# A change to a kernel

A Trainium2 kernel in raw Bass. Each change is traced through the code before it is run; then its result is given, and at the end why.

## The inputs

From the reference program:

~~~python
kernel_name = 'mk_conv_seq_d4_conv_nchw256_r4_f172ab'
~~~

The reference program's inputs, by name, type and shape:

~~~text
x: float32 [8, 64, 16, 16]
L0_conv_Wq: float32 [8, 64]
L0_conv_bq: float32 [8]
L0_conv_Wk: float32 [8, 64]
L0_conv_bk: float32 [8]
L0_conv_Wv: float32 [32, 64]
L0_conv_bv: float32 [32]
L0_conv_Wo: float32 [64, 32]
L0_conv_bo: float32 [64]
L0_conv_gamma: float32 [1]
L1_conv_Wq: float32 [8, 64]
L1_conv_bq: float32 [8]
L1_conv_Wk: float32 [8, 64]
L1_conv_bk: float32 [8]
L1_conv_Wv: float32 [64, 64]
L1_conv_bv: float32 [64]
L2_conv_gamma0: float32 [64]
L2_conv_beta0: float32 [64]
L2_conv_w0: float32 [64, 64, 3, 3]
L2_conv_gamma1: float32 [64]
L2_conv_beta1: float32 [64]
L2_conv_w1: float32 [64, 64, 3, 3]
L3_conv_weight: float32 [4, 4, 16]
L3_conv_bias: float32 [4, 16]
~~~

## The kernel

This version passes the check below.

~~~python
from contextlib import ExitStack
import concourse.bass as bass
import numpy as np
from concourse import mybir
F32 = mybir.dt.float32
F16 = mybir.dt.float16
BF16 = mybir.dt.bfloat16
U32 = mybir.dt.uint32
ALU = mybir.AluOpType
ACT = mybir.ActivationFunctionType
AX = mybir.AxisListType
P = 128
B, C, H, W = 8, 64, 16, 16
G = 2
PAIRS = B // G
N = H * W
CH = N // P
FREE = PAIRS * N
LAYERS = 2
ITERS = LAYERS * PAIRS
CQ = C // 8
CV = C // 2
PARTS = ((0, 0), (0, 1), (1, 0), (1, 1), (0, 2), (2, 0), (1, 2), (2, 1))
SPLIT = 3
DEPTH = 4
TAPS = 9
WP = W + 2
IMG = (H + 2) * WP
HALF = 512
Q = 4
CJ = C // Q
NTOT = B * N
BN_EPS = 1e-5
WARM = (4, 15, 2, 14, 3, 15)
WARM_START = (8, 4, 4, 4)
WARM_ATTENTION = 4
FP16_ROOM = 128.0
(P_BQ0, P_BK0, P_BQ1, P_BK1, P_GAMMA, P_BO, P_BV0, P_BV1, P_BNG0, P_BNB0, P_BNG1, P_BNB1,
 P_BIAS3, P_MQ1, P_MQ2, P_MK1, P_MK2) = range(17)
P_W3 = 17
P_COLS = P_W3 + Q * Q
K_ID = 0
K_MH = K_ID + P
K_FIRST = K_MH + 1
K_AVG = K_FIRST
K_DIF = K_AVG + P
K_REP = K_DIF + P
K_ONES = K_REP + Q * P
K_MASKJ = K_ONES + P
K_MASKF = K_MASKJ + C
K_HOT = K_MASKF + P
K_EPSN = K_HOT + Q
K_COLS = K_EPSN + C + 1
SHIFTS = SPLIT * G * CH
A_Q0, A_K0, A_V0, A_O0, A_Q1, A_K1, A_V1 = (P * n for n in range(7))
A_COLS = 7 * P
def constants():
    part = np.arange(P)
    same_c = part[:, None] % C == part[None, :] % C
    same_g = part[:, None] // C == part[None, :] // C
    k = np.zeros((P, K_COLS), np.float32)
    k[:, K_ID:K_ID + P] = np.eye(P)
    k[:, K_AVG:K_AVG + P] = 0.5 * same_c
    k[:, K_DIF:K_DIF + P] = np.where(same_c, np.where(same_g, 0.5, -0.5), 0)
    for q in range(Q):
        k[:C, K_REP + q * P:K_REP + (q + 1) * P] = (
            (part[:C, None] // CJ == q) & (part[:C, None] % CJ == part[None, :] % CJ))
    k[:, K_ONES:K_ONES + P] = 1.0 / (P * C * TAPS)
    k[:, K_MASKJ:K_MASKJ + C] = part[:, None] % CJ == part[None, :C] % CJ
    k[:, K_MASKF:K_MASKF + P] = same_g & (part[:, None] % CJ == part[None, :] % CJ)
    k[:, K_HOT:K_HOT + Q] = (part[:, None] % C) // CJ == np.arange(Q)
    k[:C, K_EPSN:K_EPSN + C] = BN_EPS * NTOT * np.eye(C)
    k[:, K_MH] = -0.5
    return k
def selectors():
    rows = np.arange(SHIFTS)[:, None, None] % (G * CH)
    return np.broadcast_to(rows == np.arange(G * CH)[None, :, None], (SHIFTS, G * CH, P)).astype(np.float32)
def build(nc, x, attn_w, params, consts, select, conv_w, out):
    with ExitStack() as ctx:
        def sb(name, shape, dt=F32):
            return ctx.enter_context(nc.sbuf_tensor(name, shape, dt))
        def sem(name):
            return ctx.enter_context(nc.semaphore(name))
        xs = [sb(f"x{n}", [P, FREE]) for n in range(LAYERS + 1)]
        aw = sb("aw", [P, A_COLS])
        prm = sb("prm", [P, P_COLS])
        kst = sb("kst", [P, K_COLS])
        sel = sb("sel", [SHIFTS, G * CH, P])
        cw = [sb(f"cw{n}", [P, TAPS, C]) for n in range(2)]
        wv0 = sb("wv0", [P, P])
        const0 = sb("const0", [P, 1])
        proj = sb("proj", [P, 2, 2, N])
        cut1 = sb("cut1", [P, 2, N], BF16)
        rest = sb("rest", [P, 2, N])
        cut2 = sb("cut2", [P, 2, N], BF16)
        qk = sb("qk", [P, DEPTH, 2, N], BF16)
        vt = sb("vt", [P, 2, CH, P])
        negmax = sb("negmax", [P, 2, G * CH])
        junk = sb("junk", [P, G * CH, N], BF16)
        total = sb("total", [P, 2, G * CH])
        lntot = sb("lntot", [P, 2, G * CH])
        shift = sb("shift", [P, G * CH])
        shift_r = sb("shift_r", [P, G * CH])
        shift_p = sb("shift_p", [P, 2, SPLIT, G * CH], BF16)
        shift_t = sb("shift_t", [SHIFTS, 2, P], BF16)
        sel16 = sb("sel16", [SHIFTS, G * CH, P], BF16)
        probs = sb("probs", [P, 2, G, CH, N])
        ident16 = sb("ident16", [P, P], BF16)
        stats = [sb(f"stats{n}", [P, 6 * k]) for n, k in ((0, PAIRS), (1, PAIRS), (2, 1))]
        mv = [sb(f"mv{n}", [P, 2]) for n in range(3)]
        comb = [sb(f"comb{n}", [P, 3]) for n in range(2)]
        pre = sb("pre", [P, 1])
        var = [sb(f"var{n}", [P, 1]) for n in range(2)]
        rstd = [sb(f"rstd{n}", [P, 1]) for n in range(2)]
        bn_s = [sb(f"bn_s{n}", [P, 1]) for n in range(2)]
        bn_b = [sb(f"bn_b{n}", [P, 1]) for n in range(2)]
        bn_t = [sb(f"bn_t{n}", [P, 8]) for n in range(2)]
        sign = [sb(f"sign{n}", [P, TAPS, C]) for n in range(2)]
        taps = [sb(f"taps{n}", [P, TAPS, C], BF16) for n in range(2)]
        wabs = [sb(f"wabs{n}", [P, 1]) for n in range(2)]
        emean = sb("emean", [P, 2])
        act32 = sb("act32", [P, FREE])
        conv_in = [[sb(f"conv_in{n}{g}", [P, PAIRS, H + 2, WP], F16) for g in range(G)] for n in range(2)]
        xc = sb("xc", [P, FREE])
        yc = sb("yc", [P, FREE])
        warm = sb("warm", [P, HALF], BF16)
        yt = sb("yt", [P, FREE // P, G, C + 1])
        gmask = sb("gmask", [C, Q, CJ])
        cov = sb("cov", [C, Q + 1])
        dmean = sb("dmean", [P, 1])
        means = sb("means", [P, Q])
        dd = sb("dd", [P, Q, Q])
        own = sb("own", [P, Q])
        bias3 = sb("bias3", [P, 1])
        tt = sb("tt", [P, Q, 2 * Q])
        upd = sb("upd", [P, Q, 2 * Q])
        inv = sb("inv", [P, Q - 1])
        dpiv = sb("dpiv", [P, 1])
        piv = sb("piv", [P, 1])
        prod = sb("prod", [P, Q, Q])
        coef = sb("coef", [P, Q])
        placed = sb("placed", [P, G, Q, CJ])
        final_w = sb("final_w", [P, G, Q, CJ])
        res = sb("res", [P, FREE])
        banks = [ctx.enter_context(nc.psum_tensor(f"bank{n}", [P, HALF], F32)) for n in range(8)]
        pb_qk, pb_v, pb_pv = banks[0], banks[1], banks[3]
        pb_shift = pb_v[:].bitcast(BF16)[:, 4 * P:5 * P]
        pb_s, pb_t = [banks[n] for n in (2, 4, 5)], banks[6:8]
        pb_conv = [[banks[n] for n in ns] for ns in ((0, 1, 4, 5), (6, 7, 2, 0))]
        pb_small = banks[3]
        pb_e = banks[2]
        pb_yt = banks[4:6]
        pb_gram = banks[1]
        pb_out = pb_conv[1]
        pb_warm = banks[6]
        E_COL = HALF // 2
        R_COL = 8
        D_COL = R_COL + Q * (Q + 1)
        x_in = [sem(f"x_in{n}") for n in range(PAIRS)]
        qk0_in, vo0_in, aw1_in = sem("qk0_in"), sem("vo0_in"), sem("aw1_in")
        prm_in, id_in, sel_in, kst_in = sem("prm_in"), sem("id_in"), sem("sel_in"), sem("kst_in")
        cw_in = [sem(f"cw_in{n}") for n in range(2)]
        pads_set = sem("pads_set")
        wv0_mm, wv0_set, const0_set = sem("wv0_mm"), sem("wv0_set"), sem("const0_set")
        qk_mm, qk_out = sem("qk_mm"), sem("qk_out")
        v_mm, v_out = sem("v_mm"), sem("v_out")
        s_mm, max_out = sem("s_mm"), sem("max_out")
        parts_out = sem("parts_out")
        total_out, ln_out, shift_out = sem("total_out"), sem("ln_out"), sem("shift_out")
        rows_mm, rows_out = sem("rows_mm"), sem("rows_out")
        id16_set, sel_set = sem("id16_set"), sem("sel_set")
        pow2_out = sem("pow2_out")
        cut_out, rest_out = sem("cut_out"), sem("rest_out")
        t_mm, exp_out = sem("t_mm"), sem("exp_out")
        pv_mm, x_out = sem("pv_mm"), sem("x_out")
        dve_step, w3_set = sem("dve_step"), sem("w3_set")
        sign_out, taps_out = sem("sign_out"), sem("taps_out")
        wabs_out, e_out = sem("wabs_out"), sem("e_out")
        bn_v = sem("bn_v")
        comb_mm = sem("comb_mm")
        var_out, rstd_out, bn_out = sem("var_out"), sem("rstd_out"), sem("bn_out")
        act_out, hi0_out, hi1_out, lo_out = sem("act_out"), sem("hi0_out"), sem("hi1_out"), sem("lo_out")
        conv_mm = sem("conv_mm")
        yc_out = sem("yc_out")
        yt_mm, yt_out = sem("yt_mm"), sem("yt_out")
        gram_mm, cov_out, rep_mm = sem("gram_mm"), sem("cov_out"), sem("rep_mm")
        piv_in, piv_out = sem("piv_in"), sem("piv_out")
        fw_out, fin_mm, stored = sem("fw_out"), sem("fin_mm"), sem("stored")
        bias_mm, bias_out = sem("bias_mm"), sem("bias_out")
        res_act, res_dve = sem("res_act"), sem("res_dve")
        ones_set, dmean_out, warm_set = sem("ones_set"), sem("dmean_out"), sem("warm_set")
        block = ctx.enter_context(nc.Block())
        def x_of(i):
            lay, b = divmod(i, PAIRS)
            return xs[lay][:, b * N:(b + 1) * N]
        def wait_x(eng, i):
            if i < PAIRS:
                eng.wait_ge(x_in[i], 16)
            else:
                eng.wait_ge(x_out, i - PAIRS + 1)
        def lanes(g):
            return slice(g * C, (g + 1) * C)
        def quarter(q):
            return slice(q * N, (q + 1) * N)
        def padded(t, rows, q):
            return t[rows, q, 1:H + 1, 1:W + 1]
        def img(ap):
            return ap.rearrange("p (r w) -> p r w", r=H)
        @block.sync
        def _(sp):
            sp.dma_start(xs[0][:, quarter(0)], x[:, quarter(0)]).then_inc(x_in[0], 16)
            sp.dma_start(prm[:], params).then_inc(prm_in, 16)
            for b in range(1, PAIRS):
                sp.dma_start(xs[0][:, quarter(b)], x[:, quarter(b)]).then_inc(x_in[b], 16)
            for n in range(2):
                sp.dma_start(cw[n][:], conv_w[n].rearrange("p (t c) -> p t c", t=TAPS)).then_inc(cw_in[n], 16)
            for k in range(PAIRS):
                sp.wait_ge((res_act, res_dve)[k % 2], k // 2 + 1)
                sp.dma_start(out[:, quarter(k)], res[:, quarter(k)]).then_inc(stored, 16)
            sp.wait_ge(stored, 16 * PAIRS)
        @block.gpsimd
        def _(pool):
            zeroed = [t[:].rearrange("p b r w -> p (b r w)").bitcast(U32) for t in conv_in[0] + conv_in[1]]
            nc.gpsimd.memset(yt[:, :, :, C:C + 1], 1.0).then_inc(ones_set, 1)
            for i in range(ITERS):
                pool.wait_ge(cut_out, 2 * i + 2)
                if i >= 1:
                    pool.wait_ge(parts_out, i)
                nc.gpsimd.tensor_tensor(rest[:], proj[:, i % 2], cut1[:], ALU.subtract).then_inc(rest_out, 1)
                if i < len(zeroed):
                    nc.gpsimd.memset(zeroed[i], 0).then_inc(pads_set, 1)
                if i in (4, 5):
                    n = i - 4
                    pool.wait_ge(sign_out, n + 1)
                    pool.wait_ge(pow2_out, n + 1)
                    nc.gpsimd.tensor_scalar(taps[n][:], sign[n][:], bn_t[n][:, 2:3], 1.0,
                                            ALU.mult, ALU.mult).then_inc(taps_out, 1)
            pool.wait_ge(id_in, 16)
            mh = kst[:, K_MH:K_MH + 1]
            for n in range(2):
                pool.wait_ge(var_out, n + 1)
                nc.gpsimd.tensor_tensor(rstd[n][:], var[n][:], mh, ALU.pow).then_inc(rstd_out, 1)
            pool.wait_ge(piv_in, 1)
            nc.gpsimd.tensor_tensor(piv[:], dpiv[:], mh, ALU.pow).then_inc(piv_out, 1)
        @block.scalar
        def _(act):
            act.dma_start(aw[:, A_Q0:A_V0], attn_w[:, A_Q0:A_V0]).then_inc(qk0_in, 16)
            act.dma_start(aw[:, A_V0:A_Q1], attn_w[:, A_V0:A_Q1]).then_inc(vo0_in, 16)
            act.dma_start(kst[:, 0:K_FIRST], consts[:, 0:K_FIRST]).then_inc(id_in, 16)
            act.dma_start(sel[:], select).then_inc(sel_in, 16)
            act.dma_start(aw[:, A_Q1:], attn_w[:, A_Q1:]).then_inc(aw1_in, 16)
            act.dma_start(kst[:, K_FIRST:], consts[:, K_FIRST:]).then_inc(kst_in, 16)
            nc.scalar.preload_act_table_set("natural_log_exp_and_others")
            act.wait_ge(prm_in, 16)
            def value_weights():
                act.wait_ge(wv0_mm, 1)
                nc.scalar.activation(wv0[:], pb_e[:, 0:P], ACT.Identity,
                                     scale=prm[:, P_GAMMA:P_GAMMA + 1]).then_inc(wv0_set, 1)
            def project_out(i):
                act.wait_ge(qk_mm, i + 1)
                if i >= 2:
                    act.wait_ge(parts_out, i - 1)
                bq, bk = (P_BQ0, P_BK0) if i < PAIRS else (P_BQ1, P_BK1)
                for o, bias in enumerate((bq, bk)):
                    nc.scalar.activation(proj[:, i % 2, o, :], pb_qk[:, o * N:(o + 1) * N], ACT.Identity,
                                         bias=prm[:, bias:bias + 1]).then_inc(qk_out, 1)
            def totals(i, g):
                if i >= 2:
                    act.wait_ge(shift_out, i - 1)
                act.wait_ge(max_out, 2 * i + g + 1)
                for t in range(CH):
                    n = g * CH + t
                    nc.scalar.activation(junk[:, n, :], pb_s[(2 * i + g) % 3][:, t * N:(t + 1) * N], ACT.Exp,
                                         bias=negmax[:, i % 2, n:n + 1],
                                         accum_out=total[:, i % 2, n:n + 1]).then_inc(total_out, 1)
                if g == 1:
                    act.wait_ge(total_out, 4 * i + 4)
                    nc.scalar.activation(lntot[:, i % 2, :], total[:, i % 2, :], ACT.Ln).then_inc(ln_out, 1)
            def exps(i):
                if i >= 2:
                    act.wait_ge(pv_mm, i - 1)
                for g in range(G):
                    act.wait_ge(t_mm, 2 * i + g + 1)
                    nc.scalar.activation(probs[:, i % 2, g], pb_t[g][:].rearrange("p (t n) -> p t n", t=CH),
                                         ACT.Exp).then_inc(exp_out, 1)
            def values_out(i):
                act.wait_ge(v_mm, i + 1)
                if i >= 2:
                    act.wait_ge(pv_mm, i - 1)
                nc.scalar.activation(vt[:, i % 2], pb_v[:, 0:CH * P].rearrange("p (t c) -> p t c", t=CH),
                                     ACT.Identity).then_inc(v_out, 1)
            def shift_rows(i):
                act.wait_ge(rows_mm, i + 1)
                if i >= 2:
                    act.wait_ge(t_mm, 2 * (i - 1))
                nc.scalar.activation(shift_t[:, i % 2, :], pb_shift[0:SHIFTS],
                                     ACT.Identity).then_inc(rows_out, 1)
            for i in range(-3, ITERS):
                if 0 <= i + 1 < ITERS:
                    totals(i + 1, 0)
                if i >= 0:
                    shift_rows(i)
                if 0 <= i + 1 < ITERS:
                    values_out(i + 1)
                if i + 3 < ITERS:
                    project_out(i + 3)
                if i >= 0:
                    exps(i)
                if 0 <= i + 1 < ITERS:
                    totals(i + 1, 1)
                if i == -3:
                    value_weights()
                if i == -1:
                    for n in range(2):
                        act.wait_ge(cw_in[n], 16)
                        nc.scalar.activation(sign[n][:], cw[n][:], ACT.Sign).then_inc(sign_out, 1)
            for n in range(2):
                act.wait_ge(bn_out, n + 1)
                for q in range(PAIRS):
                    src = xs[LAYERS][:, quarter(q)] if n == 0 else pb_conv[0][q][:, 0:N]
                    if n == 1:
                        act.wait_ge(lo_out, 2 * q + 2)
                    nc.scalar.activation(act32[:, quarter(q)], src, ACT.Relu, scale=bn_s[n][:],
                                         bias=bn_b[n][:]).then_inc(act_out, 1)
                    if n == 0 and q == 0:
                        act.wait_ge(pads_set, 4)
                    rows = lanes(1)
                    nc.scalar.activation(padded(conv_in[n][1], rows, q), img(src[rows]), ACT.Relu,
                                         scale=bn_s[n][rows], bias=bn_b[n][rows]).then_inc(hi1_out, 1)
            act.wait_ge(ones_set, 1)
            for q in range(PAIRS):
                act.wait_ge(yt_mm, q + 1)
                nc.scalar.activation(yt[:, 2 * q:2 * q + 2, :, 0:C],
                                     pb_yt[q % 2][:, 0:2 * P].rearrange("p (k g c) -> p k g c", k=2, g=G),
                                     ACT.Identity).then_inc(yt_out, 1)
            act.wait_ge(bias_out, 1)
            for q in range(0, PAIRS, 2):
                act.wait_ge(fin_mm, q + 1)
                nc.scalar.activation(res[:, quarter(q)], pb_out[q][:, 0:N], ACT.Identity,
                                     bias=bias3[:]).then_inc(res_act, 1)
        @block.tensor
        def _(pe):
            mm = nc.tensor.matmul
            ident = kst[:, K_ID:K_ID + P]
            def value_weights():
                pe.wait_ge(vo0_in, 16)
                pe.wait_ge(prm_in, 16)
                mm(pb_e[:, 0:P], aw[0:C, A_V0:A_V0 + P], aw[0:C, A_O0:A_O0 + P], start=True, stop=True)
                mm(pb_e[:, P:P + 1], aw[0:C, A_O0:A_O0 + P], prm[0:C, P_BV0:P_BV0 + 1],
                   start=True, stop=True).then_inc(wv0_mm, 1)
            def keep_warm(count, bank=pb_warm):
                for _ in range(count):
                    mm(bank[:], warm[:, 0:P], warm[:], start=True, stop=True)
            def project(i):
                wait_x(pe, i)
                if i >= 1:
                    pe.wait_ge(qk_out, 2 * i)
                if i in (0, PAIRS):
                    pe.wait_ge(qk0_in if i == 0 else aw1_in, 16)
                q0, k0 = (A_Q0, A_K0) if i < PAIRS else (A_Q1, A_K1)
                mm(pb_qk[:, 0:N], aw[:, q0:q0 + P], x_of(i), start=True, stop=True)
                mm(pb_qk[:, N:2 * N], aw[:, k0:k0 + P], x_of(i), start=True, stop=True).then_inc(qk_mm, 1)
            def values(i):
                if i >= PAIRS:
                    wait_x(pe, i)
                if i >= 1:
                    pe.wait_ge(v_out, i)
                if i >= 2:
                    pe.wait_ge(rows_out, i - 1)
                if i == 0:
                    pe.wait_ge(wv0_set, 1)
                wv = wv0[:] if i < PAIRS else aw[:, A_V1:A_V1 + P]
                for t in range(CH):
                    last = mm(pb_v[:, t * P:(t + 1) * P], x_of(i)[:, t * P:(t + 1) * P], wv,
                              start=True, stop=True)
                last.then_inc(v_mm, 1)
            def scores(i):
                pe.wait_ge(parts_out, i + 1)
                for g in range(G):
                    unit = 2 * i + g
                    if unit >= 3:
                        pe.wait_ge(total_out, CH * (unit - 2))
                    if i == 0 and g == 0:
                        pe.wait_ge(const0_set, 1)
                    rows = slice(C * g, C * (g + 1))
                    for t in range(CH):
                        last = mm(pb_s[unit % 3][:, t * N:(t + 1) * N], qk[rows, i % DEPTH, 0, t * P:(t + 1) * P],
                                  qk[rows, i % DEPTH, 1, :], start=True, stop=True)
                    last.then_inc(s_mm, 1)
            def scores_t(i):
                pe.wait_ge(rows_out, i + 1)
                if i == 0:
                    pe.wait_ge(sel_set, 1)
                for g in range(G):
                    if i >= 1:
                        pe.wait_ge(exp_out, 2 * i - 1 + g)
                    rows = slice(C * g, C * (g + 1))
                    for t in range(CH):
                        mm(pb_t[g][:, t * N:(t + 1) * N], qk[rows, i % DEPTH, 1, t * P:(t + 1) * P],
                           qk[rows, i % DEPTH, 0, :], start=True, stop=True, skip_group_check=True)
                        for u in range(CH):
                            col = t * N + u * P
                            last = mm(pb_t[g][:, col:col + P], sel16[:, g * CH + u, :], shift_t[:, i % 2, :],
                                      start=False, stop=True, skip_group_check=True)
                    last.then_inc(t_mm, 1)
            def shifts_to_rows(i):
                pe.wait_ge(shift_out, i + 1)
                if i == 0:
                    pe.wait_ge(id16_set, 1)
                nc.tensor.transpose(pb_shift[0:SHIFTS],
                                    shift_p[:, i % 2].rearrange("p s n -> p (s n)"),
                                    ident16[:]).then_inc(rows_mm, 1)
            def mix(i):
                pe.wait_ge(v_out, i + 1)
                if i >= 1:
                    pe.wait_ge(x_out, i)
                if i == PAIRS:
                    pe.wait_ge(kst_in, 16)
                    pe.wait_ge(wabs_out, 2)
                    for n in range(2):
                        mm(pb_pv[:, E_COL + n:E_COL + n + 1], kst[:, K_ONES:K_ONES + P], wabs[n][:],
                           start=True, stop=True)
                for g in range(G):
                    pe.wait_ge(exp_out, 2 * i + g + 1)
                    for t in range(CH):
                        last = mm(pb_pv[g * C:(g + 1) * C, 0:N], vt[:, i % 2, t, g * C:(g + 1) * C],
                                  probs[:, i % 2, g, t, :], start=(t == 0), stop=(t == CH - 1))
                last.then_inc(pv_mm, 1)
            pe.wait_ge(warm_set, 1)
            keep_warm(WARM_START[0], pb_pv)
            for i in range(-3, ITERS):
                if i + 3 < ITERS:
                    project(i + 3)
                if i == -3:
                    value_weights()
                if i < 0:
                    keep_warm(WARM_START[i + 4], pb_pv)
                if i + 3 >= ITERS:
                    pe.wait_ge(qk_out, 2 * ITERS)
                    keep_warm(WARM_ATTENTION, pb_qk)
                if i >= 0:
                    shifts_to_rows(i)
                    scores_t(i)
                if 0 <= i + 2 < ITERS:
                    scores(i + 2)
                if i >= 0:
                    mix(i)
                if 0 <= i + 2 < ITERS:
                    values(i + 2)
            def combine(n):
                mm(pb_small[:, 0:2], kst[:, K_AVG:K_AVG + P], mv[n][:], start=True, stop=True)
                mm(pb_small[:, 2:3], kst[:, K_DIF:K_DIF + P], mv[n][:, 0:1], start=True,
                   stop=True).then_inc(comb_mm, 1)
            def conv_taps(n, q, some):
                for k in some:
                    dy, dx = divmod(k, 3)
                    for g in range(G):
                        last = mm(img(pb_conv[n][q][lanes(g), 0:N]), taps[n][:, k, :],
                                  conv_in[n][g][:, q, dy:dy + H, dx:dx + W],
                                  start=(k == 0), stop=(k == TAPS - 1))
                if k == TAPS - 1:
                    last.then_inc(conv_mm, 1)
            def conv(n, q):
                pe.wait_ge(lo_out, 2 * (n * PAIRS + q + 1))
                conv_taps(n, q, range(TAPS))
            def transposed(q):
                pe.wait_ge(yc_out, q + 1)
                if q >= 2:
                    pe.wait_ge(yt_out, q - 1)
                for k in range(2):
                    col = (2 * q + k) * P
                    last = nc.tensor.transpose(pb_yt[q % 2][:, k * P:(k + 1) * P], yc[:, col:col + P], ident)
                last.then_inc(yt_mm, 1)
            def gram(q):
                pe.wait_ge(yt_out, q + 1)
                for k in range(2 * q, 2 * q + 2):
                    for g in range(G):
                        last = mm(pb_gram[0:C, 0:C + 1], yt[:, k, g, 0:C], yt[:, k, g, :], start=False,
                                  stop=(q == PAIRS - 1 and k == 2 * q + 1 and g == G - 1))
                if q == PAIRS - 1:
                    last.then_inc(gram_mm, 1)
            keep_warm(WARM[0], pb_qk)
            pe.wait_ge(bn_v, 1)
            pe.wait_ge(x_out, ITERS)
            combine(0)
            keep_warm(WARM[1], pb_qk)
            pe.wait_ge(taps_out, 2)
            for q in range(PAIRS):
                conv(0, q)
            keep_warm(WARM[2])
            pe.wait_ge(bn_v, 2)
            combine(1)
            keep_warm(WARM[3])
            conv(1, 0)
            conv(1, 1)
            pe.wait_ge(bn_v, 3)
            mm(pb_small[:, 0:1], kst[:, K_AVG:K_AVG + P], mv[2][:, 0:1], start=True, stop=True).then_inc(comb_mm, 1)
            conv(1, 2)
            mm(pb_gram[0:C, 0:C + 1], kst[0:C, K_ID:K_ID + C], kst[0:C, K_EPSN:K_EPSN + C + 1],
               start=True, stop=False)
            transposed(0)
            pe.wait_ge(lo_out, 4 * PAIRS)
            conv_taps(1, PAIRS - 1, range(0, 4))
            gram(0)
            transposed(1)
            conv_taps(1, PAIRS - 1, range(4, TAPS))
            transposed(2)
            gram(1)
            transposed(3)
            gram(2)
            gram(3)
            keep_warm(WARM[4])
            pe.wait_ge(cov_out, 2)
            for q in range(Q):
                mm(pb_small[:, R_COL + q * (Q + 1):R_COL + (q + 1) * (Q + 1)],
                   kst[0:C, K_REP + q * P:K_REP + (q + 1) * P], cov[:], start=True, stop=True)
            mm(pb_small[:, D_COL:D_COL + 1], kst[0:C, K_AVG:K_AVG + P], cov[:, Q:Q + 1],
               start=True, stop=True).then_inc(rep_mm, 1)
            keep_warm(WARM[5])
            pe.wait_ge(fw_out, 1)
            pe.wait_ge(dmean_out, 1)
            mix_w = final_w[:].rearrange("p g q j -> p (g q j)")
            mm(pb_small[:, D_COL + 1:D_COL + 2], mix_w, dmean[:], start=True, stop=True).then_inc(bias_mm, 1)
            for q in range(PAIRS):
                mm(pb_out[q][:, 0:N], mix_w, yc[:, quarter(q)], start=True, stop=True).then_inc(fin_mm, 1)
        @block.vector
        def _(dve):
            ve = nc.vector
            steps = [0]
            def step(ins):
                ins.then_inc(dve_step, 1)
                steps[0] += 1
                dve.wait_ge(dve_step, steps[0])
            ve.memset(warm[:].bitcast(U32), 0).then_inc(warm_set, 1)
            dve.wait_ge(prm_in, 16)
            def power_of_two(n):
                t, col = bn_t[n], (P_BNG0, P_BNG1)[n]
                step(ve.tensor_reduce(t[:, 0:1], prm[:, col:col + 2], AX.X, ALU.max, apply_absolute_value=True))
                step(ve.tensor_scalar(t[:, 1:2], t[:, 0:1], 1e-30, 1.0 / FP16_ROOM, ALU.max, ALU.mult))
                step(ve.tensor_scalar(t[:, 2:3].bitcast(U32), t[:, 1:2].bitcast(U32), 0x7F800000, None,
                                      ALU.bitwise_and))
                ve.reciprocal(t[:, 3:4], t[:, 2:3]).then_inc(pow2_out, 1)
                dve.wait_ge(pow2_out, n + 1)
                step(ve.tensor_scalar(t[:, 4:6], prm[:, col:col + 2], t[:, 3:4], None, ALU.mult))
            def layer_constants():
                dve.wait_ge(wv0_set, 1)
                ve.tensor_scalar(const0[:], pb_e[:, P:P + 1], prm[:, P_BO:P_BO + 1],
                                 prm[:, P_GAMMA:P_GAMMA + 1], ALU.add, ALU.mult).then_inc(const0_set, 1)
                dve.wait_ge(id_in, 16)
                ve.tensor_copy(ident16[:], kst[:, K_ID:K_ID + P]).then_inc(id16_set, 1)
                dve.wait_ge(sel_in, 16)
                ve.tensor_copy(sel16[:], sel[:]).then_inc(sel_set, 1)
            def weight_sums():
                for n in range(2):
                    dve.wait_ge(cw_in[n], 16)
                    ve.tensor_reduce(wabs[n][:], cw[n][:], AX.XY, ALU.add,
                                     apply_absolute_value=True).then_inc(wabs_out, 1)
                ve.tensor_copy(tt[:, :, Q:2 * Q],
                               prm[:, P_W3:P_W3 + Q * Q].rearrange("p (i r) -> p i r", i=Q)).then_inc(w3_set, 1)
            def maxima(i, g):
                if i >= 2:
                    dve.wait_ge(shift_out, i - 1)
                dve.wait_ge(s_mm, 2 * i + g + 1)
                ve.tensor_reduce(negmax[:, i % 2, g * CH:(g + 1) * CH],
                                 pb_s[(2 * i + g) % 3][:].rearrange("p (t n) -> p t n", t=CH),
                                 AX.X, ALU.max, negate=True).then_inc(max_out, 1)
            def cut_first(i):
                dve.wait_ge(qk_out, 2 * i + 2)
                if i >= 1:
                    dve.wait_ge(rest_out, i)
                for o, m in enumerate((P_MQ1, P_MK1)):
                    ve.tensor_scalar(cut1[:, o], proj[:, i % 2, o], prm[:, m:m + 1], None,
                                     ALU.mult).then_inc(cut_out, 1)
            def cut_second(i):
                dve.wait_ge(rest_out, i + 1)
                for o, m in enumerate((P_MQ2, P_MK2)):
                    last = ve.tensor_scalar(cut2[:, o], rest[:, o], prm[:, m:m + 1], None, ALU.mult)
                step(last)
                if i >= DEPTH:
                    dve.wait_ge(t_mm, 2 * (i - DEPTH + 1))
                ve.tensor_tensor(qk[:, i % DEPTH], rest[:], cut2[:], ALU.subtract).then_inc(parts_out, 1)
            def shifts(i):
                dve.wait_ge(ln_out, i + 1)
                if i >= 2:
                    dve.wait_ge(rows_mm, i - 1)
                p = shift_p[:, i % 2]
                ve.tensor_tensor(shift[:], negmax[:, i % 2, :], lntot[:, i % 2, :], ALU.subtract)
                step(ve.tensor_tensor(p[:, 0, :], negmax[:, i % 2, :], lntot[:, i % 2, :], ALU.subtract))
                ve.tensor_tensor(shift_r[:], shift[:], p[:, 0, :], ALU.subtract)
                step(ve.tensor_tensor(p[:, 1, :], shift[:], p[:, 0, :], ALU.subtract))
                ve.tensor_tensor(p[:, 2, :], shift_r[:], p[:, 1, :], ALU.subtract).then_inc(shift_out, 1)
            def add_shortcut(i):
                lay, b = divmod(i, PAIRS)
                dve.wait_ge(pv_mm, i + 1)
                const = const0[:] if lay == 0 else prm[:, P_BV1:P_BV1 + 1]
                if i == PAIRS:
                    ve.tensor_copy(emean[:], pb_pv[:, E_COL:E_COL + 2]).then_inc(e_out, 1)
                cols = slice(b * N, (b + 1) * N)
                ve.scalar_tensor_tensor(xs[lay + 1][:, cols], pb_pv[:, 0:N], const, xs[lay][:, cols],
                                        ALU.add, ALU.add).then_inc(x_out, 1)
            def statistics(i):
                b = i - PAIRS
                dve.wait_ge(x_out, i + 1)
                step(ve.bn_stats(stats[0][:, 6 * b:6 * b + 6], xs[LAYERS][:, b * N:(b + 1) * N]))
                if i == PAIRS:
                    dve.wait_ge(e_out, 1)
                    step(ve.tensor_scalar(bn_t[1][:, 4:5], bn_t[1][:, 4:5], emean[:, 0:1], None, ALU.mult))
                    step(ve.tensor_tensor(bn_t[1][:, 6:7], emean[:, 0:1], emean[:, 0:1], ALU.mult))
            for i in range(-3, ITERS + 1):
                if i >= 1:
                    add_shortcut(i - 1)
                if 0 <= i < ITERS:
                    shifts(i)
                if 0 <= i + 2 < ITERS:
                    cut_second(i + 2)
                if 0 <= i + 1 < ITERS:
                    maxima(i + 1, 1)
                if i + 3 < ITERS:
                    cut_first(i + 3)
                if 0 <= i + 2 < ITERS:
                    maxima(i + 2, 0)
                if i > PAIRS:
                    statistics(i - 1)
                if i == -3:
                    layer_constants()
                if i == -2:
                    power_of_two(0)
                if i == -1:
                    weight_sums()
                    power_of_two(1)
            dve.wait_ge(kst_in, 16)
            for n in range(2):
                if n == 1:
                    for q in range(PAIRS):
                        dve.wait_ge(conv_mm, q + 1)
                        step(ve.bn_stats(stats[1][:, 6 * q:6 * q + 6], pb_conv[0][q][:, 0:N]))
                ve.bn_aggr(mv[n][:], stats[n][:]).then_inc(bn_v, 1)
                dve.wait_ge(comb_mm, n + 1)
                t = bn_t[n]
                step(ve.tensor_copy(comb[n][:], pb_small[:, 0:3]))
                c = comb[n]
                step(ve.scalar_tensor_tensor(var[n][:], c[:, 2:3], c[:, 2:3], c[:, 1:2], ALU.mult, ALU.add))
                factor = 1.0 if n == 0 else t[:, 6:7]
                ve.tensor_scalar(var[n][:], var[n][:], factor, BN_EPS, ALU.mult, ALU.add).then_inc(var_out, 1)
                dve.wait_ge(rstd_out, n + 1)
                step(ve.tensor_tensor(bn_s[n][:], t[:, 4:5], rstd[n][:], ALU.mult))
                ve.scalar_tensor_tensor(bn_b[n][:], c[:, 0:1], bn_s[n][:], t[:, 5:6], ALU.mult, ALU.subtract,
                                        reverse1=True).then_inc(bn_out, 1)
                dve.wait_ge(pads_set, 4)
                for q in range(PAIRS):
                    at = n * PAIRS + q
                    dve.wait_ge(act_out, at + 1)
                    ve.tensor_copy(padded(conv_in[n][0], lanes(0), q),
                                   img(act32[lanes(0), quarter(q)])).then_inc(hi0_out, 1)
                    for g, hi_out in enumerate((hi0_out, hi1_out)):
                        dve.wait_ge(hi_out, at + 1)
                        ve.tensor_tensor(padded(conv_in[n][g], lanes(1 - g), q),
                                         img(act32[lanes(g), quarter(q)]), padded(conv_in[n][g], lanes(g), q),
                                         ALU.subtract).then_inc(lo_out, 1)
            first = quarter(0)
            dve.wait_ge(conv_mm, PAIRS + 1)
            step(ve.scalar_tensor_tensor(yc[:, first], pb_conv[1][0][:, 0:N], emean[:, 1:2],
                                         xs[LAYERS][:, first], ALU.mult, ALU.add))
            step(ve.bn_stats(stats[2][:], yc[:, first]))
            ve.bn_aggr(mv[2][:], stats[2][:]).then_inc(bn_v, 1)
            dve.wait_ge(comb_mm, 3)
            step(ve.tensor_copy(pre[:], pb_small[:, 0:1]))
            ve.tensor_scalar(yc[:, first], yc[:, first], pre[:], None, ALU.subtract).then_inc(yc_out, 1)
            step(ve.tensor_scalar(xc[:, N:], xs[LAYERS][:, N:], pre[:], None, ALU.subtract))
            for q in range(1, PAIRS):
                dve.wait_ge(conv_mm, PAIRS + q + 1)
                ve.scalar_tensor_tensor(yc[:, quarter(q)], pb_conv[1][q][:, 0:N], emean[:, 1:2],
                                        xc[:, quarter(q)], ALU.mult, ALU.add).then_inc(yc_out, 1)
            dve.wait_ge(gram_mm, 1)
            ve.tensor_copy(cov[:, Q:Q + 1], pb_gram[0:C, C:C + 1]).then_inc(cov_out, 1)
            step(ve.tensor_tensor(gmask[:].rearrange("p q j -> p (q j)"), pb_gram[0:C, 0:C],
                                  kst[0:C, K_MASKJ:K_MASKJ + C], ALU.mult))
            ve.tensor_reduce(cov[:, 0:Q], gmask[:], AX.X, ALU.add).then_inc(cov_out, 1)
            dve.wait_ge(rep_mm, 1)
            dve.wait_ge(w3_set, 1)
            rep = pb_small[:, R_COL:R_COL + Q * (Q + 1)].rearrange("p (i r) -> p i r", i=Q)
            step(ve.tensor_scalar(means[:], rep[:, :, Q], 1.0 / NTOT, None, ALU.mult))
            step(ve.tensor_tensor(dd[:], means[:].unsqueeze(2).to_broadcast([P, Q, Q]),
                                  means[:].unsqueeze(1).to_broadcast([P, Q, Q]), ALU.mult))
            step(ve.scalar_tensor_tensor(tt[:, :, 0:Q], rep[:, :, 0:Q], 1.0 / NTOT, dd[:], ALU.mult,
                                         ALU.subtract))
            for j in range(Q - 1):
                left, rows = Q - 1 - j, 2 * Q - 1 - j
                step(ve.reciprocal(inv[:, j:j + 1], tt[:, j, j:j + 1]))
                col = tt[:, j:j + 1, j + 1:].to_broadcast([P, left, rows])
                lij = tt[:, j, j + 1:Q].unsqueeze(2).to_broadcast([P, left, rows])
                step(ve.scalar_tensor_tensor(upd[:, j + 1:, j + 1:], col, inv[:, j:j + 1], lij,
                                             ALU.mult, ALU.mult))
                step(ve.tensor_tensor(tt[:, j + 1:, j + 1:], tt[:, j + 1:, j + 1:], upd[:, j + 1:, j + 1:],
                                      ALU.subtract))
            hot = kst[:, K_HOT:K_HOT + Q]
            diag = tt[:].rearrange("p i r -> p (i r)")[:, 0:(Q - 1) * (2 * Q + 1) + 1:2 * Q + 1]
            step(ve.tensor_tensor(own[:], diag, hot, ALU.mult))
            ve.tensor_reduce(dpiv[:], own[:], AX.X, ALU.add).then_inc(piv_in, 1)
            step(ve.tensor_tensor(prod[:], tt[:, :, Q:2 * Q].rearrange("p i r -> p r i"),
                                  hot.unsqueeze(1).to_broadcast([P, Q, Q]), ALU.mult))
            step(ve.tensor_reduce(coef[:], prod[:], AX.X, ALU.add))
            ve.tensor_scalar(dmean[:], pb_small[:, D_COL:D_COL + 1], -2.0 / NTOT, None,
                             ALU.mult).then_inc(dmean_out, 1)
            spread = coef[:].unsqueeze(1).unsqueeze(3).to_broadcast([P, G, Q, CJ])
            step(ve.tensor_tensor(placed[:], kst[:, K_MASKF:K_MASKF + P]
                                  .rearrange("p (g q j) -> p g q j", g=G, q=Q), spread, ALU.mult))
            dve.wait_ge(piv_out, 1)
            ve.tensor_scalar(final_w[:], placed[:], piv[:], None, ALU.mult).then_inc(fw_out, 1)
            dve.wait_ge(bias_mm, 1)
            ve.tensor_scalar(bias3[:], pb_small[:, D_COL + 1:D_COL + 2], prm[:, P_BIAS3:P_BIAS3 + 1], None,
                             ALU.add).then_inc(bias_out, 1)
            dve.wait_ge(bias_out, 1)
            for q in range(1, PAIRS, 2):
                dve.wait_ge(fin_mm, q + 1)
                ve.tensor_scalar(res[:, quarter(q)], pb_out[q][:, 0:N], bias3[:], None,
                                 ALU.add).then_inc(res_dve, 1)
def kernel(**inputs):
    import concourse.bacc as bacc
    from concourse.bass_utils import run_bass_kernel_spmd
    a = {name: np.asarray(v) for name, v in inputs.items()}
    def halves(m):
        return np.concatenate([m, m], axis=0)
    def diagonal(m, rows=C):
        out = np.zeros((P, P), m.dtype)
        out[0:m.shape[0], 0:m.shape[1]] = m
        out[rows:rows + m.shape[0], C:C + m.shape[1]] = m
        return out
    x = a["x"].reshape(G, PAIRS, C, N).transpose(0, 2, 1, 3).reshape(P, FREE)
    def groups(m):
        out = np.zeros(m.shape[:-1] + (C,), m.dtype)
        for n in range(len(PARTS)):
            out[..., n * CQ:(n + 1) * CQ] = m
        return out
    attn_w = np.concatenate([
        diagonal(groups(a["L0_conv_Wq"].T)), diagonal(groups(a["L0_conv_Wk"].T)),
        diagonal(a["L0_conv_Wv"], CV), diagonal(a["L0_conv_Wo"].T, CV),
        diagonal(groups(a["L1_conv_Wq"].T)), diagonal(groups(a["L1_conv_Wk"].T)),
        diagonal(a["L1_conv_Wv"].T)], axis=1)
    params = np.zeros((P, P_COLS), np.float32)
    for g in range(G):
        row = g * C
        for lay, (pq, pk) in enumerate(((P_BQ0, P_BK0), (P_BQ1, P_BK1))):
            params[row:row + C, pq] = groups(a[f"L{lay}_conv_bq"])
            params[row:row + C, pk] = groups(a[f"L{lay}_conv_bk"])
        for n, (part_q, part_k) in enumerate(PARTS):
            at = slice(row + n * CQ, row + (n + 1) * CQ)
            params[at, P_MQ1], params[at, P_MQ2] = part_q >= 1, part_q == 2
            params[at, P_MK1], params[at, P_MK2] = part_k >= 1, part_k == 2
        params[g * CV:(g + 1) * CV, P_BV0] = a["L0_conv_bv"]
    params[:, P_GAMMA] = a["L0_conv_gamma"][0]
    for col, name in ((P_BO, "L0_conv_bo"), (P_BV1, "L1_conv_bv"), (P_BNG0, "L2_conv_gamma0"),
                      (P_BNB0, "L2_conv_beta0"), (P_BNG1, "L2_conv_gamma1"), (P_BNB1, "L2_conv_beta1")):
        params[:, col] = halves(a[name])
    params[:, P_BIAS3] = halves(a["L3_conv_bias"].reshape(C))
    w3 = a["L3_conv_weight"].transpose(2, 1, 0).reshape(CJ, Q * Q)
    params[:, P_W3:P_W3 + Q * Q] = np.concatenate([w3] * (G * Q), axis=0)
    conv_w = [halves(a[f"L2_conv_w{n}"].reshape(C, C, TAPS).transpose(1, 2, 0).reshape(C, TAPS * C))
              for n in range(2)]
    nc = bacc.Bacc("TRN2", target_bir_lowering=False, num_devices=1)
    arrays = {"x_in": x, "attn_w": attn_w, "params": params, "consts": constants(),
              "select": selectors().reshape(SHIFTS, G * CH * P),
              "conv_w0": conv_w[0], "conv_w1": conv_w[1]}
    arrays = {name: np.ascontiguousarray(v) for name, v in arrays.items()}
    t = {name: nc.dram_tensor(name, v.shape, mybir.dt.from_np(v.dtype), kind="ExternalInput").ap()
         for name, v in arrays.items()}
    out = nc.dram_tensor("out", (P, FREE), F32, kind="ExternalOutput").ap()
    build(nc, t["x_in"], t["attn_w"], t["params"], t["consts"],
          t["select"].rearrange("p (n m) -> p n m", n=G * CH), [t["conv_w0"], t["conv_w1"]], out)
    r = run_bass_kernel_spmd(nc, [arrays], core_ids=[0])
    got = r.results[0]["out"]
    return got.reshape(G, C, PAIRS, N).transpose(0, 2, 1, 3).reshape(B, C, H, W)
~~~

## The check

Each version is built for the chip and then run in the instruction-level simulator with its race detector on. The run must end, and the outputs must be finite and agree with the reference within bounds. A version can fail by a data race, a semaphore race, a deadlock, NaN or inf, wrong values, a read of memory that it has not written, or a refusal by the build. The simulator fills memory that was never written with NaN and refuses most reads of bytes that still belong to an earlier tile. The race detector takes semaphore waits and drains, with what follows from them, as order. Queue order serves between TensorE's matmuls and transposes, except in the row-tile case below; on another engine it does not order a compute instruction's write after an earlier compute instruction's read, whatever the distance. It also counts as data races, when nothing orders them, two engines on one PSUM bank and 32-partition quadrant, reads included; two matmuls from different row tiles of one tiling mode into one bank and quadrant; and two Pool instructions in which different Q7 cores both read or both write the same 16 partitions, the cores being counted from each operand's start partition. A wait on an engine's compute instruction covers its earlier compute instructions. Most reads of SBUF or PSUM bytes last written under another tensor's name are refused, padding included.

## Change 1, to the kernel above

~~~diff
--- before.py
+++ after.py
@@ -153,7 +153,7 @@
         pb_gram = banks[1]
         pb_out = pb_conv[1]
         pb_warm = banks[6]
-        E_COL = HALF // 2
+        E_COL = 4
         R_COL = 8
         D_COL = R_COL + Q * (Q + 1)
         x_in = [sem(f"x_in{n}") for n in range(PAIRS)]
@@ -175,7 +175,7 @@
         pv_mm, x_out = sem("pv_mm"), sem("x_out")
         dve_step, w3_set = sem("dve_step"), sem("w3_set")
         sign_out, taps_out = sem("sign_out"), sem("taps_out")
-        wabs_out, e_out = sem("wabs_out"), sem("e_out")
+        wabs_out, e_mm = sem("wabs_out"), sem("e_mm")
         bn_v = sem("bn_v")
         comb_mm = sem("comb_mm")
         var_out, rstd_out, bn_out = sem("var_out"), sem("rstd_out"), sem("bn_out")
@@ -210,10 +210,16 @@
         def _(sp):
             sp.dma_start(xs[0][:, quarter(0)], x[:, quarter(0)]).then_inc(x_in[0], 16)
             sp.dma_start(prm[:], params).then_inc(prm_in, 16)
-            for b in range(1, PAIRS):
+            sp.dma_start(aw[:, A_V0:A_Q1], attn_w[:, A_V0:A_Q1]).then_inc(vo0_in, 16)
+            sp.dma_start(xs[0][:, quarter(1)], x[:, quarter(1)]).then_inc(x_in[1], 16)
+            sp.dma_start(kst[:, 0:K_FIRST], consts[:, 0:K_FIRST]).then_inc(id_in, 16)
+            sp.dma_start(sel[:], select).then_inc(sel_in, 16)
+            for b in range(2, PAIRS):
                 sp.dma_start(xs[0][:, quarter(b)], x[:, quarter(b)]).then_inc(x_in[b], 16)
+            sp.dma_start(aw[:, A_Q1:], attn_w[:, A_Q1:]).then_inc(aw1_in, 16)
             for n in range(2):
                 sp.dma_start(cw[n][:], conv_w[n].rearrange("p (t c) -> p t c", t=TAPS)).then_inc(cw_in[n], 16)
+            sp.dma_start(kst[:, K_FIRST:], consts[:, K_FIRST:]).then_inc(kst_in, 16)
             for k in range(PAIRS):
                 sp.wait_ge((res_act, res_dve)[k % 2], k // 2 + 1)
                 sp.dma_start(out[:, quarter(k)], res[:, quarter(k)]).then_inc(stored, 16)
@@ -229,12 +235,11 @@
                 nc.gpsimd.tensor_tensor(rest[:], proj[:, i % 2], cut1[:], ALU.subtract).then_inc(rest_out, 1)
                 if i < len(zeroed):
                     nc.gpsimd.memset(zeroed[i], 0).then_inc(pads_set, 1)
-                if i in (4, 5):
-                    n = i - 4
-                    pool.wait_ge(sign_out, n + 1)
-                    pool.wait_ge(pow2_out, n + 1)
-                    nc.gpsimd.tensor_scalar(taps[n][:], sign[n][:], bn_t[n][:, 2:3], 1.0,
-                                            ALU.mult, ALU.mult).then_inc(taps_out, 1)
+            for n in range(2):
+                pool.wait_ge(sign_out, n + 1)
+                pool.wait_ge(pow2_out, n + 1)
+                nc.gpsimd.tensor_scalar(taps[n][:], sign[n][:], bn_t[n][:, 2:3], 1.0,
+                                        ALU.mult, ALU.mult).then_inc(taps_out, 1)
             pool.wait_ge(id_in, 16)
             mh = kst[:, K_MH:K_MH + 1]
             for n in range(2):
@@ -245,11 +250,6 @@
         @block.scalar
         def _(act):
             act.dma_start(aw[:, A_Q0:A_V0], attn_w[:, A_Q0:A_V0]).then_inc(qk0_in, 16)
-            act.dma_start(aw[:, A_V0:A_Q1], attn_w[:, A_V0:A_Q1]).then_inc(vo0_in, 16)
-            act.dma_start(kst[:, 0:K_FIRST], consts[:, 0:K_FIRST]).then_inc(id_in, 16)
-            act.dma_start(sel[:], select).then_inc(sel_in, 16)
-            act.dma_start(aw[:, A_Q1:], attn_w[:, A_Q1:]).then_inc(aw1_in, 16)
-            act.dma_start(kst[:, K_FIRST:], consts[:, K_FIRST:]).then_inc(kst_in, 16)
             nc.scalar.preload_act_table_set("natural_log_exp_and_others")
             act.wait_ge(prm_in, 16)
             def value_weights():
@@ -310,10 +310,10 @@
                     totals(i + 1, 1)
                 if i == -3:
                     value_weights()
-                if i == -1:
-                    for n in range(2):
-                        act.wait_ge(cw_in[n], 16)
-                        nc.scalar.activation(sign[n][:], cw[n][:], ACT.Sign).then_inc(sign_out, 1)
+                if i in (ITERS - 3, ITERS - 2):
+                    n = i - (ITERS - 3)
+                    act.wait_ge(cw_in[n], 16)
+                    nc.scalar.activation(sign[n][:], cw[n][:], ACT.Sign).then_inc(sign_out, 1)
             for n in range(2):
                 act.wait_ge(bn_out, n + 1)
                 for q in range(PAIRS):
@@ -414,12 +414,6 @@
                 pe.wait_ge(v_out, i + 1)
                 if i >= 1:
                     pe.wait_ge(x_out, i)
-                if i == PAIRS:
-                    pe.wait_ge(kst_in, 16)
-                    pe.wait_ge(wabs_out, 2)
-                    for n in range(2):
-                        mm(pb_pv[:, E_COL + n:E_COL + n + 1], kst[:, K_ONES:K_ONES + P], wabs[n][:],
-                           start=True, stop=True)
                 for g in range(G):
                     pe.wait_ge(exp_out, 2 * i + g + 1)
                     for t in range(CH):
@@ -483,6 +477,11 @@
             pe.wait_ge(bn_v, 1)
             pe.wait_ge(x_out, ITERS)
             combine(0)
+            pe.wait_ge(wabs_out, 2)
+            for n in range(2):
+                last = mm(pb_small[:, E_COL + n:E_COL + n + 1], kst[:, K_ONES:K_ONES + P], wabs[n][:],
+                          start=True, stop=True)
+            last.then_inc(e_mm, 1)
             keep_warm(WARM[1], pb_qk)
             pe.wait_ge(taps_out, 2)
             for q in range(PAIRS):
@@ -550,13 +549,10 @@
                 ve.tensor_copy(ident16[:], kst[:, K_ID:K_ID + P]).then_inc(id16_set, 1)
                 dve.wait_ge(sel_in, 16)
                 ve.tensor_copy(sel16[:], sel[:]).then_inc(sel_set, 1)
-            def weight_sums():
-                for n in range(2):
-                    dve.wait_ge(cw_in[n], 16)
-                    ve.tensor_reduce(wabs[n][:], cw[n][:], AX.XY, ALU.add,
-                                     apply_absolute_value=True).then_inc(wabs_out, 1)
-                ve.tensor_copy(tt[:, :, Q:2 * Q],
-                               prm[:, P_W3:P_W3 + Q * Q].rearrange("p (i r) -> p i r", i=Q)).then_inc(w3_set, 1)
+            def weight_sum(n):
+                dve.wait_ge(cw_in[n], 16)
+                ve.tensor_reduce(wabs[n][:], cw[n][:], AX.XY, ALU.add,
+                                 apply_absolute_value=True).then_inc(wabs_out, 1)
             def maxima(i, g):
                 if i >= 2:
                     dve.wait_ge(shift_out, i - 1)
@@ -593,8 +589,6 @@
                 lay, b = divmod(i, PAIRS)
                 dve.wait_ge(pv_mm, i + 1)
                 const = const0[:] if lay == 0 else prm[:, P_BV1:P_BV1 + 1]
-                if i == PAIRS:
-                    ve.tensor_copy(emean[:], pb_pv[:, E_COL:E_COL + 2]).then_inc(e_out, 1)
                 cols = slice(b * N, (b + 1) * N)
                 ve.scalar_tensor_tensor(xs[lay + 1][:, cols], pb_pv[:, 0:N], const, xs[lay][:, cols],
                                         ALU.add, ALU.add).then_inc(x_out, 1)
@@ -602,10 +596,6 @@
                 b = i - PAIRS
                 dve.wait_ge(x_out, i + 1)
                 step(ve.bn_stats(stats[0][:, 6 * b:6 * b + 6], xs[LAYERS][:, b * N:(b + 1) * N]))
-                if i == PAIRS:
-                    dve.wait_ge(e_out, 1)
-                    step(ve.tensor_scalar(bn_t[1][:, 4:5], bn_t[1][:, 4:5], emean[:, 0:1], None, ALU.mult))
-                    step(ve.tensor_tensor(bn_t[1][:, 6:7], emean[:, 0:1], emean[:, 0:1], ALU.mult))
             for i in range(-3, ITERS + 1):
                 if i >= 1:
                     add_shortcut(i - 1)
@@ -623,14 +613,18 @@
                     statistics(i - 1)
                 if i == -3:
                     layer_constants()
-                if i == -2:
-                    power_of_two(0)
-                if i == -1:
-                    weight_sums()
-                    power_of_two(1)
+                if i in (ITERS - 3, ITERS - 2):
+                    weight_sum(i - (ITERS - 3))
+                    power_of_two(i - (ITERS - 3))
+            ve.tensor_copy(tt[:, :, Q:2 * Q],
+                           prm[:, P_W3:P_W3 + Q * Q].rearrange("p (i r) -> p i r", i=Q)).then_inc(w3_set, 1)
             dve.wait_ge(kst_in, 16)
             for n in range(2):
                 if n == 1:
+                    dve.wait_ge(e_mm, 1)
+                    step(ve.tensor_copy(emean[:], pb_small[:, E_COL:E_COL + 2]))
+                    step(ve.tensor_scalar(bn_t[1][:, 4:5], bn_t[1][:, 4:5], emean[:, 0:1], None, ALU.mult))
+                    step(ve.tensor_tensor(bn_t[1][:, 6:7], emean[:, 0:1], emean[:, 0:1], ALU.mult))
                     for q in range(PAIRS):
                         dve.wait_ge(conv_mm, q + 1)
                         step(ve.bn_stats(stats[1][:, 6 * q:6 * q + 6], pb_conv[0][q][:, 0:N]))
~~~

### Trace

1. Hunks in order.
- `E_COL` goes from 256 to 4. It is now a column of `pb_small`, which is `banks[3]`, the same bank as `pb_pv`.
- Semaphore `e_out` is replaced by `e_mm`.
- SP now issues the DMAs for `vo0_in`, `id_in`, `sel_in`, `aw1_in` and `kst_in`, with `kst[:, K_FIRST:]` last.
- Pool: the `taps[n]` scaling moves after the loop, with its `sign_out` and `pow2_out` waits.
- ACT loses five DMAs; `Sign` of `cw[n]` moves to i = 5, 6 (ITERS = 8).
- PE `mix`: the `i == PAIRS` block goes, with `pe.wait_ge(kst_in, 16)`, `pe.wait_ge(wabs_out, 2)` and two matmuls.
- PE tail: after `combine(0)`, a `wabs_out` wait, two matmuls into `pb_small[:, 4:6]`, increment of `e_mm`.
- DVE: `weight_sum(n)` and `power_of_two(n)` at i = 5, 6; the `tt` copy after the loop; the `emean` copy and the `bn_t[1]` updates move to `n == 1` behind `e_mm`.

2. DMA move. Each transfer keeps its own semaphore and increment of 16, and no SP wait precedes them. `aw`, `sel` and `kst[:, 0:129]` are still read behind `vo0_in`, `aw1_in`, `sel_in`, `id_in`. The `kst_in` readers are traced next.

3. The removed `pe.wait_ge(kst_in, 16)`. PE reads `kst[:, K_AVG:...]` (column 129 on) first in `combine(0)`. Is the DMA still ordered before it? `combine(0)` follows `pe.wait_ge(bn_v, 1)`. DVE runs `dve.wait_ge(kst_in, 16)` and then `ve.bn_aggr(mv[n][:], stats[n][:]).then_inc(bn_v, 1)`. The chain DMA, DVE wait, `bn_v`, PE wait orders it, and the `K_ONES` read comes after the same wait. No PE read of columns 129 and up remains inside the loop.

4. Deadlock check on the moved producers. Pool loop trip i needs `cut_out >= 2i+2` and `parts_out >= i`. DVE issues `cut_first(7)` at i = 4 and `cut_second(7)` at i = 5, which needs `rest_out >= 8`. Pool trip 7 needs `parts_out >= 7`, from `cut_second(6)` at DVE i = 4. Pool no longer stops for `sign_out` inside the loop, so it finishes. It then waits `sign_out` 1, 2 (ACT i = 5, 6, behind `cw_in` only) and `pow2_out` 1, 2 (DVE i = 5, 6). It then waits `var_out >= 1`. PE waits `taps_out >= 2` and `wabs_out >= 2`, both reached before the DVE loop ends. DVE waits `e_mm >= 1` at n = 1; PE raises it right after `combine(0)` without needing anything later from DVE. No cycle forms.

5. `bn_t`, `wabs`, `tt`, `emean` in SBUF. Pool reads `bn_t[n][:, 2:3]` after `pow2_out >= n+1`, raised by the reciprocal that follows the stepped write of column 2. DVE's later writes go to columns 4:6 and 6:7, disjoint bytes. `bn_t[1][:, 4:5]` is written under `step` at i = 6 and updated at n = 1 under `step`; `t[:, 6:7]` is written before `factor` reads it. `emean` is written by a stepped copy before its readers. `tt[:, :, 4:8]` is read after `dve.wait_ge(w3_set, 1)`. `wabs[n]` is read by PE after `wabs_out >= 2`. All of these are ordered.

6. Shapes and columns. The new matmul has lhsT `kst[:, K_ONES:K_ONES+128]` in SBUF, rhs `wabs[n]` of [128, 1], output one fp32 column on 128 partitions of bank 3: legal operands. Columns 4, 5 miss 0:3 (`combine`) and 8 onward (`R_COL`). Each has `start=True`; the Trainium skill page "PSUM — Partial Sum Buffer" states that this clears written-bits over the bank and leaves data, so columns 0:3 keep their values. Columns 4:6 were last read by `add_shortcut(7)` as part of `pb_pv[:, 0:N]`; `pe.wait_ge(x_out, ITERS)` covers that read.

7. Bank 3 after `combine(0)`. PE issues, in order:
- `mm(pb_small[:, 0:2], ...)`
- `mm(pb_small[:, 2:3], ...).then_inc(comb_mm, 1)`, so `comb_mm` = 1
- `pe.wait_ge(wabs_out, 2)`
- `mm(pb_small[:, 4:5], ...)`, `mm(pb_small[:, 5:6], ...)`, then `e_mm` = 1.

DVE at n = 0 issues:
- `ve.bn_aggr(...).then_inc(bn_v, 1)`
- `dve.wait_ge(comb_mm, 1)`
- `step(ve.tensor_copy(comb[n][:], pb_small[:, 0:3]))`.

Is the DVE read of columns 0:3 ordered against PE's writes to columns 4 and 5? In one direction, DVE has waited only `comb_mm >= 1`, raised by the matmul before the two new ones; the `e_mm` wait sits under `if n == 1`, later in DVE's stream. In the other direction, PE's latest knowledge of DVE is `bn_v >= 1`, `x_out >= 8` and `wabs_out >= 2`. `wabs_out` reached 2 at DVE i = 6, `x_out` reached 8 at i = 8, and `bn_v` comes from the instruction just before the copy. None follows the copy. The copy only raises `dve_step`, which PE never waits on.

Both accesses span partitions 0 to 127 of bank 3, so all four quadrants are shared. The check counts two engines on one bank and quadrant as a data race, and the same skill page warns that disjoint columns of one bank × quadrant collide on the chip. The pair is unordered on every schedule: a data race.

8. Why the old placement had no such pair. There the matmuls into columns 256 and 257 were issued before the `mix(4)` matmuls whose last raised `pv_mm`, behind `pe.wait_ge(x_out, 4)`, and DVE read the bank only after `pv_mm >= 5`. The new ones come after the increment that releases DVE, so that cover is gone.

9. Later uses of bank 3. The `emean` copy reads columns 4:6 after `e_mm >= 1`. PE's next write there is `combine(1)` after `pe.wait_ge(bn_v, 2)`, raised by the `bn_aggr` that follows the stepped copy. `keep_warm(WARM[1], pb_qk)` uses bank 0 and `conv(0, q)` banks 0, 1, 4, 5, so neither touches bank 3. That read is ordered both ways.

10. ACT neighbours. `Sign` at i = 5, 6 sits after `totals(i+1, 1)`, reads `cw[n]` behind `cw_in[n]` and writes `sign[n]`, which Pool reads only after `sign_out`. DVE reads `cw[n]` too, a read against a read in SBUF. Nothing conflicts here.

11. Weighing. The dropped `kst_in` wait is replaced by the `bn_v` chain, no wait cycle forms, and values would be unchanged in arithmetic. The one fault is step 7: the two new matmuls write bank 3 with no semaphore relating them to DVE's copy of `pb_small[:, 0:3]` at n = 0. It is certain whichever side runs first, and nothing earlier in the run fails. The version is expected to stop with a data race, a PSUM bank conflict between TensorE and VectorE on bank 3.

Verdict before the run: it fails with a data race (chance of passing: 3 in 100).

### Result

The version failed with a data race.

~~~text
PsumBankConflict: PSUM bank conflict (core 0): DVE READ(bank3) and the earlier PE WRITE(bank3) both use PSUM bank 3, partitions 0-31, and nothing orders them: the earlier instruction is PE instruction #242 and engine DVE is only synchronized with PE instructions through #240.
Prior Instruction I-724 :  PE Matmult out=[dt.float32@bank3_set+5:[[512, 128], [1, 1]]] in=[dt.float32@wabs1_set:[[1, 128], [1, 1]], dt.float32@kst_set+897:[[1286, 128], [1, 128]]] start_tensor_calc=True stop_tensor_calc=True tile_size=(128, 128) tile_position=(0, 0)  update:S[e_mm]++1
Current Instruction I-1235 : DVE TensorCopy wait:S[comb_mm]>=1 out=[dt.float32@comb0_set:[[3, 128], [1, 3]]] in=[dt.float32@bank3_set:[[512, 128], [1, 3]]]  update:S[dve_step]++1
~~~

## Trying a fix

Step 7 found this fault: I-1235 is DVE's stepped copy at n = 0, released by `comb_mm`, and I-724 is the matmul into column 5 that raises `e_mm`. DVE's knowledge of PE stops at #240, the comb_mm matmul; the write is #242.

~~~diff
--- before.py
+++ after.py
@@ -477,5 +477,4 @@
             pe.wait_ge(bn_v, 1)
             pe.wait_ge(x_out, ITERS)
-            combine(0)
             pe.wait_ge(wabs_out, 2)
             for n in range(2):
@@ -483,4 +482,5 @@
                           start=True, stop=True)
             last.then_inc(e_mm, 1)
+            combine(0)
             keep_warm(WARM[1], pb_qk)
             pe.wait_ge(taps_out, 2)
~~~

Both column matmuls now precede `combine(0)`, so `comb_mm` >= 1 covers all four writes to bank 3. The `bn_v` and `x_out` waits still order the constants and the earlier DVE read. `combine(0)` clears written-bits but leaves columns 4:6, which `emean` reads before `combine(1)`. `wabs_out` reaches 2 before `bn_v` rises, so no cycle forms. A second fault that the first one hid is the remaining, small risk. Chance of passing: 93 in 100.

The patched version passed the check.

The run confirms that issuing both column matmuls before `combine(0)` removes the conflict; the patched version was not run on a chip. The patch cures the fault and keeps every part of the change. It gives up releasing DVE's copy before those two matmuls. The `e_mm` wait at `n == 1` is now implied by `comb_mm >= 1`. Another place to mend was DVE's stream: that wait placed before the copy at `n == 0`.

## Why change 1 failed

The deciding rule, from the check and the Trainium skill page "PSUM — Partial Sum Buffer", is that two engines may not use one bank and quadrant unordered, even on disjoint columns. Before the change these matmuls preceded the `pv_mm` increment of `mix(4)`, so DVE's `pv_mm >= 5` covered them.

A chip is exposed too (not run): that page states that overlapping accesses raise `PSUM_COLLISION` and that the reader mostly gets wrong data.

The trace in hindsight. Step 7 decided it and named the pair that the message reports. Step 8 named the cover that the move removed. The patched version keeps the moved DMAs, the dropped `pe.wait_ge(kst_in, 16)` and the late `Sign`, `weight_sum` and `power_of_two`, so the closures of steps 2, 3, 5 and 10 hold in the simulator, and so does step 4's conclusion that no cycle forms. One sentence of step 4 is false: it has `taps_out` reach 2 before the DVE loop ends. Pool raises `taps_out` after its own loop, and DVE's loop never waits for it, so only `wabs_out` is sure to be reached by then. PE's wait still ends, because Pool's two scalings need only `sign_out` and `pow2_out`, which ACT and DVE raise without waiting for anything that PE does after that wait. The trace named no second fault, and the passing run showed none.

To carry over. When a matmul is moved to follow the instruction whose increment releases another engine's PSUM read, check its output bank and quadrants, not its columns: the reader's wait does not cover matmuls issued after that increment.
